# Renaming the vector engine's helper that forms the low half of a float32r split, at its definition and its call sites

A Trainium2 kernel in raw Bass, reviewed for correctness before it was run.

## The reference

~~~python
import numpy as np
import jax
import jax.numpy as jnp
def _softmax(x, axis=-1):
    return jax.nn.softmax(x, axis=axis)
def _gelu(x):
    return jax.nn.gelu(x, approximate=True)
def _silu(x):
    return jax.nn.silu(x)
def _sigmoid(x):
    return jax.nn.sigmoid(x)
def _layernorm(x, axis=-1, eps=1e-05):
    m = jnp.mean(x, axis=axis, keepdims=True)
    v = jnp.var(x, axis=axis, keepdims=True)
    return (x - m) / jnp.sqrt(v + eps)
def _scatter_add(tgt, idx, src, axis=0):
    return tgt.at[idx].add(src)
def _segment_sum(src, seg, n):
    return jax.ops.segment_sum(src, seg, n)
kernel_name = 'mk_recurrent_d1_jaxref_r4_507147'
def setup_inputs(seed: int=0):
    np.random.seed(seed)
    _w = jnp.asarray
    def _L0_attn_setup():
        import jax, jax.numpy as jnp
        import numpy as np
        import math
        NUM_RFS = 256
        DIM = 256
        OUT_DIM = 256
        B, S = (4, 512)
        def _rfs(xw, ab, AB, gs):
            dot_products = jnp.einsum('...d,rd->...r', xw, ab[:, None] * gs)
            correction = (0.5 * jnp.sum(xw * xw, axis=-1))[..., None] * (ab * ab)
            return 1.0 / math.sqrt(NUM_RFS) * AB * jnp.exp(dot_products - correction)
        key = jax.random.key(seed)
        k1, k2, k3, k4 = jax.random.split(key, 4)
        x = jax.random.normal(k1, (B, S, DIM), dtype=jnp.float32) * 0.03
        input_weights = jax.random.normal(k2, (OUT_DIM, DIM), dtype=jnp.float32) * 0.03
        xis = jax.random.uniform(k3, (NUM_RFS,), dtype=jnp.float32) * 0.5
        proj_matrix = jax.random.normal(k4, (NUM_RFS, DIM), dtype=jnp.float32)
        return {'x': x, 'input_weights': input_weights, 'xis': xis, 'proj_matrix': proj_matrix}
    _L0_attn_in = _L0_attn_setup()
    def _L0_ffn_setup():
        import jax, jax.numpy as jnp
        import numpy as np
        D_IN, D_HID = (256, 1024)
        def _ternary(key, shape):
            return jax.random.randint(key, shape, -1, 2).astype(jnp.float32)
        def _tlin(x, w, s):
            return jnp.einsum('bsi,oi->bso', x, w) * s
        key = jax.random.key(seed)
        ks = jax.random.split(key, 12)
        inv = lambda fan: 1.0 / np.sqrt(fan).astype(np.float32)
        return {'x': jax.random.normal(ks[0], (4, 512, D_IN), dtype=jnp.float32), 'w1_w': _ternary(ks[1], (D_HID, D_IN)), 'w1_s': jax.random.uniform(ks[2], (D_HID,), dtype=jnp.float32) * inv(D_IN), 'w2_w': _ternary(ks[3], (D_HID, D_IN)), 'w2_s': jax.random.uniform(ks[4], (D_HID,), dtype=jnp.float32) * inv(D_IN), 'h1_w': _ternary(ks[5], (D_HID, D_HID)), 'h1_s': jax.random.uniform(ks[6], (D_HID,), dtype=jnp.float32) * inv(D_HID), 'h2_w': _ternary(ks[7], (D_HID, D_HID)), 'h2_s': jax.random.uniform(ks[8], (D_HID,), dtype=jnp.float32) * inv(D_HID), 'w3_w': _ternary(ks[9], (D_IN, D_HID)), 'w3_s': jax.random.uniform(ks[10], (D_IN,), dtype=jnp.float32) * inv(D_HID)}
    _L0_ffn_in = _L0_ffn_setup()
    _d = {'L0_attn_x': _L0_attn_in['x'], 'L0_attn_input_weights': _L0_attn_in['input_weights'], 'L0_attn_xis': _L0_attn_in['xis'], 'L0_attn_proj_matrix': _L0_attn_in['proj_matrix'], 'L0_ffn_w1_w': _L0_ffn_in['w1_w'], 'L0_ffn_w1_s': _L0_ffn_in['w1_s'], 'L0_ffn_w2_w': _L0_ffn_in['w2_w'], 'L0_ffn_w2_s': _L0_ffn_in['w2_s'], 'L0_ffn_h1_w': _L0_ffn_in['h1_w'], 'L0_ffn_h1_s': _L0_ffn_in['h1_s'], 'L0_ffn_h2_w': _L0_ffn_in['h2_w'], 'L0_ffn_h2_s': _L0_ffn_in['h2_s'], 'L0_ffn_w3_w': _L0_ffn_in['w3_w'], 'L0_ffn_w3_s': _L0_ffn_in['w3_s']}
    _x0 = _d['L0_attn_x']
    _d['L0_attn_x'] = jax.random.normal(jax.random.fold_in(jax.random.key(seed), 1), (8, 1024, 256), dtype=_x0.dtype)
    del _x0
    return _d
def reference(L0_attn_x, L0_attn_input_weights, L0_attn_xis, L0_attn_proj_matrix, L0_ffn_w1_w, L0_ffn_w1_s, L0_ffn_w2_w, L0_ffn_w2_s, L0_ffn_h1_w, L0_ffn_h1_s, L0_ffn_h2_w, L0_ffn_h2_s, L0_ffn_w3_w, L0_ffn_w3_s):
    def _L0_attn_ref(x, input_weights, xis, proj_matrix):
        import jax, jax.numpy as jnp
        import numpy as np
        import math
        NUM_RFS = 256
        DIM = 256
        OUT_DIM = 256
        B, S = (4, 512)
        def _rfs(xw, ab, AB, gs):
            dot_products = jnp.einsum('...d,rd->...r', xw, ab[:, None] * gs)
            correction = (0.5 * jnp.sum(xw * xw, axis=-1))[..., None] * (ab * ab)
            return 1.0 / math.sqrt(NUM_RFS) * AB * jnp.exp(dot_products - correction)
        ab = xis
        AB = jnp.exp(xis)
        weights = _rfs(input_weights, ab, AB, proj_matrix)
        feats = _rfs(x, ab, AB, proj_matrix)
        return jnp.einsum('bsr,or->bso', feats, weights)
    def _L0_ffn_ref(x, w1_w, w1_s, w2_w, w2_s, h1_w, h1_s, h2_w, h2_s, w3_w, w3_s):
        import jax, jax.numpy as jnp
        import numpy as np
        D_IN, D_HID = (256, 1024)
        def _ternary(key, shape):
            return jax.random.randint(key, shape, -1, 2).astype(jnp.float32)
        def _tlin(x, w, s):
            return jnp.einsum('bsi,oi->bso', x, w) * s
        h = jax.nn.silu(_tlin(x, w1_w, w1_s)) * _tlin(x, w2_w, w2_s)
        h = jax.nn.gelu(_tlin(h, h1_w, h1_s), approximate=False)
        h = jax.nn.gelu(_tlin(h, h2_w, h2_s), approximate=False)
        return _tlin(h, w3_w, w3_s)
    x = L0_attn_x
    xn = _layernorm(x, axis=-1)
    s = _L0_attn_ref(xn, L0_attn_input_weights, L0_attn_xis, L0_attn_proj_matrix)
    g = _silu(_L0_ffn_ref(xn, L0_ffn_w1_w, L0_ffn_w1_s, L0_ffn_w2_w, L0_ffn_w2_s, L0_ffn_h1_w, L0_ffn_h1_s, L0_ffn_h2_w, L0_ffn_h2_s, L0_ffn_w3_w, L0_ffn_w3_s))
    x = x + s * g
    return x
_drawn_inputs = setup_inputs
def setup_inputs(seed=0):
    import zlib
    import numpy as np
    out = dict(_drawn_inputs(seed))
    spreads = {}
    factors = {}
    for name, (base, spread) in spreads.items():
        noise = np.random.default_rng([zlib.crc32(name.encode()), seed]).standard_normal(out[name].shape)
        drawn = base * np.exp(spread * noise) if base else spread * noise
        out[name] = jnp.asarray(drawn.astype(out[name].dtype))
    for name, factor in factors.items():
        out[name] = (out[name] * factor).astype(out[name].dtype)
    return out
~~~

## The kernel before

This version passed the check below.

~~~python
from contextlib import ExitStack
import concourse.bass as bass
from concourse import mybir
P = 128
D = 256
H = 1024
R = 256
T = 512
NB = T // P
KD = D // P
KH = H // P
RSQRT_SEED = float(0x5F3759DF)
ALU = mybir.AluOpType
ACT = mybir.ActivationFunctionType
F32 = mybir.dt.float32
F32R = mybir.dt.float32r
I32 = mybir.dt.int32
FF, DOT, H1, H2, USES = "gated", "features", "hidden 1", "hidden 2", 26
FIRST = {FF: 0, H1: 8, DOT: 16, H2: 18}
LATER = {FF: 0, DOT: 8, H1: 10, H2: 18}
NSTAGE = 3
PAIRS = [(2, 3), (6, 7), (0, 1)]
BANK_DOT = (6, 7)
BANK_XT = (6, 7)
BANK_Y = (0, 1)
BANK_Y_LAST = (6, 7, 2, 3)
BANK_S = (4, 5)
BANK_Q = 5
BANK_FLAG = (1, 1, 4)
BANK_PT = 4
BANK_WT = 0
BANK_QW = 1
BANK_DW = 0
BANK_BESIDE = (4, 5, 0)
def use(t, what, m=0):
    return USES * t + (LATER if t else FIRST)[what] + m
def hidden_bank(t, layer, m):
    if t == 0 and layer == 0 and m < len(BANK_BESIDE):
        return BANK_BESIDE[m]
    return (m + 2) % 4
def layer_chunks():
    out = [("w1", k) for k in range(KD)] + [("w2", k) for k in range(KD)]
    out += [("h1", k) for k in range(KH)] + [("h2", k) for k in range(KH)]
    out += [("w3", k) for k in range(0, KH, 4)]
    return out
def build(nc, x, win, proj, cols_in, w3s_in, wT, out):
    NT = x.shape[0] // T
    chunks = layer_chunks()
    n_of = {name: sum(c[0] == name for c in chunks) for name in ("w1", "w2", "h1", "h2", "w3")}
    cover = [n_of["w1"] + n_of["w2"], n_of["h1"], n_of["h2"] + n_of["w3"]]
    upto = [cover[0], cover[0] + cover[1], sum(cover)]
    with ExitStack() as ctx:
        def sb(name, shape, dt=F32):
            return ctx.enter_context(nc.sbuf_tensor(name, shape, dt))
        def sem(name):
            return ctx.enter_context(nc.semaphore(name))
        W = {
            "w1": sb("w1", [P, KD, H], F32R), "w2": sb("w2", [P, KD, H], F32R),
            "h1": sb("h1", [P, KH, H], F32R), "h2": sb("h2", [P, KH, H], F32R),
            "w3": sb("w3", [P, KH, D], F32R),
        }
        PT = sb("PT", [P, 2, KD, R], F32R)
        WS = sb("WS", [P, 2, KD, D], F32R)
        with nc.sbuf_tensor("land", [P, KH, 1024], F32) as land:
            pass
        bufB = sb("bufB", [P, KH, 2, T], F32R)
        A = [sb("bufA", [P, KH, 2, T], F32R), bufB]
        xT = sb("xT", [P, KD, 2, T], F32R)
        F = sb("F", [P, KD, 2, T], F32R)
        qrow = sb("qrow", [P, T])
        stage = sb("stage", [P, NSTAGE, T])
        xin = sb("xin", [P, NB, D])
        res = sb("res", [P, NB, D])
        yt = sb("yt", [P, 2, T])
        WF = sb("WF", [P, KD, D])
        qw = sb("qw", [P, D])
        piece = sb("piece", [P, 2, 256])
        lo = sb("lo", [P, 2, 256], F32R)
        QB = sb("QB", [P, NB, P])
        cols = sb("cols", [P, 34])
        w3s = sb("w3s", [P, D])
        ident = sb("ident", [P, P])
        ones = sb("ones", [P, 1])
        ck = sb("ck", [P, 32])
        ckr = sb("ckr", [P, 3])
        flags = sb("flags", [1, 3], I32)
        st = sb("st", [P, NB, 6])
        mv = sb("mv", [P, NB, 2])
        sm = sb("sm", [P, 4, NB])
        ss = sb("ss", [P, NB])
        ssw = sb("ssw", [P, KD])
        ab2 = sb("ab2", [P, KD])
        amp = sb("amp", [P, 3, KD])
        ps = ctx.enter_context(nc.psum_tensor("ps", [P, 8, T], F32))
        s_par = sem("s_par")
        s_pj = sem("s_pj")
        s_w3s = sem("s_w3s")
        s_wi = sem("s_wi")
        s_x = sem("s_x")
        s_x0 = sem("s_x0")
        s_res = sem("s_res")
        s_out = sem("s_out")
        g_cst = sem("g_cst")
        p_pw = sem("p_pw")
        p_qw = sem("p_qw")
        p_fl = sem("p_fl")
        p_dw = sem("p_dw")
        p_xT = sem("p_xT")
        p_q = sem("p_q")
        p_st = sem("p_st")
        p_y = sem("p_y")
        p_s = sem("p_s")
        a_ck = sem("a_ck")
        a_ab = sem("a_ab")
        a_pj = sem("a_pj")
        a_sqw = sem("a_sqw")
        a_sq = sem("a_sq")
        a_ew = sem("a_ew")
        a_hi = sem("a_hi")
        a_st = sem("a_st")
        a_y = sem("a_y")
        v_c = sem("v_c")
        v_ck = sem("v_ck")
        v_qw = sem("v_qw")
        v_pt = sem("v_pt")
        v_dw = sem("v_dw")
        v_wt = sem("v_wt")
        v_ckr = sem("v_ckr")
        v_fl = sem("v_fl")
        v_xn = sem("v_xn")
        v_qb = sem("v_qb")
        v_qr = sem("v_qr")
        v_xT = sem("v_xT")
        v_b = sem("v_b")
        v_e = sem("v_e")
        v_st = sem("v_st")
        v_y = sem("v_y")
        v_o = sem("v_o")
        lay = ("ff", "h1", "h2", "w3")
        g_raw = {n: [sem(f"g_raw_{n}{i}") for i in range(2)] for n in lay}
        g_lo = {n: sem("g_lo_" + n) for n in lay}
        p_us = {n: sem("p_us_" + n) for n in lay}
        def scale_col(layer, m):
            return cols[:, 8 * layer + m:8 * layer + m + 1]
        xis = cols[:, 32:34]
        def buf(t, layer):
            return A[(3 * t + layer) % 2]
        NS = KH + 2
        flat = [v[:, :, :].rearrange("p a b -> p (a b)") for v in (res, yt)]
        slots = [land[:, k, :] for k in range(KH)] + flat
        s_ck = [sem(f"s_ck{i}") for i in range(NS)]
        slot_of = [0, 1, 2, 3, 4, 5, 6, 7, 0, 1, 2, 3, 4, 5, 6, 7, 4, 5, 6, 7, 8, 9]
        assert len(slot_of) == len(chunks)
        def landed(i):
            return s_ck[slot_of[i]], 16 * slot_of[:i + 1].count(slot_of[i])
        def cuts(t):
            n = T if t + 1 < NT else D
            return [(j, slice(c, c + n)) for j in range(2) for c in range(0, T, n)]
        def y_of(t, b):
            if t + 1 == NT:
                return ps[:, BANK_Y_LAST[b], 0:D]
            return ps[:, BANK_Y[b // 2], (b % 2) * D:(b % 2 + 1) * D]
        def in_slot_before(i):
            return max((j for j in range(i) if slot_of[j] == slot_of[i]), default=None)
        pj = slots[8].rearrange("p (a b) -> p a b", a=4)[:, 0:2, :]
        wi = slots[9].rearrange("p (a b) -> p a b", a=4)[:, 0:2, :]
        QBw = slots[9][:, 2 * D:3 * D].rearrange("p (a b) -> p a b", a=2)
        w_kpm = {n: w.rearrange("(k p) m -> p k m", p=P) for n, w in wT.items()}
        x_t = x.rearrange("(t p b) d -> t p b d", p=P, b=NB)
        o_t = out.rearrange("(t p b) d -> t p b d", p=P, b=NB)
        def in_halves(v):
            return v.rearrange("p (a b) -> p a b", a=2)
        block = ctx.enter_context(nc.Block())
        def chunk_dst(i):
            name, k = chunks[i]
            if name == "w3":
                return W[name][:, k:k + 4, :].rearrange("p a b -> p (a b)")
            return W[name][:, k, :]
        @block.sync
        def _(sp):
            sp.dma_start(xin[:, 0:2, :], x_t[0][:, 0:2, :]).then_inc(s_x0, 16)
            sp.dma_start(xin[:, 2:4, :], x_t[0][:, 2:4, :]).then_inc(s_x, 16)
            sp.dma_start(cols[:, :], cols_in).then_inc(s_par, 16)
            sp.dma_start(pj[:, :, :], proj.rearrange("(a p) d -> p a d", p=P)).then_inc(s_pj, 16)
            sp.dma_start(wi[:, :, :], win.rearrange("(a p) d -> p a d", p=P)).then_inc(s_wi, 16)
            def load_x(t):
                sp.wait_ge(p_xT, KD * t)
                sp.wait_ge(a_sq, NB * t)
                sp.dma_start(xin[:, :, :], x_t[t]).then_inc(s_x, 16)
            for i, (name, k) in enumerate(chunks):
                if slot_of[i] == 8:
                    sp.wait_ge(p_qw, 1)
                    sp.wait_ge(a_sqw, 2)
                if in_slot_before(i) is not None:
                    sp.wait_ge(v_ck, in_slot_before(i) + 1)
                n = 4 if name == "w3" else 1
                sp.dma_start(slots[slot_of[i]].rearrange("p (a b) -> p a b", a=n),
                             w_kpm[name][:, k:k + n, :]).then_inc(landed(i)[0], 16)
                if i + 1 == upto[0]:
                    sp.dma_start(w3s[:, :], w3s_in).then_inc(s_w3s, 16)
                if i + 1 == upto[1] and NT > 1:
                    load_x(1)
            sp.wait_ge(v_ck, len(chunks))
            def store(t):
                for i, (j, c) in enumerate(cuts(t)):
                    b = slice(2 * j + c.start // D, 2 * j + c.stop // D)
                    sp.wait_ge(v_o, 2 * t + i + 1)
                    sp.dma_start(o_t[t][:, b, :], res[:, b, :]).then_inc(s_out, 16)
            for t in range(NT):
                if t:
                    store(t - 1)
                    sp.wait_ge(s_out, 32 * t)
                sp.dma_start(res[:, :, :], x_t[t]).then_inc(s_res, 16)
                if t + 2 < NT:
                    load_x(t + 2)
            store(NT - 1)
            sp.wait_ge(s_out, 32 * (NT - 1) + 16 * len(cuts(NT - 1)))
        @block.gpsimd
        def _(pool):
            pool.memset(ident[:, :], 0.0).then_inc(g_cst, 1)
            pool.memset(ones[:, :], 1.0).then_inc(g_cst, 1)
            pool.wait_ge(g_cst, 2)
            pool.affine_select(out=ident[:, :], in_=ident[:, :], compare_op=ALU.not_equal, fill=1.0,
                               base=0, pattern=[[-1, P]], channel_multiplier=1).then_inc(g_cst, 1)
            def stream(name, t, pieces):
                n0 = t * len(pieces)
                def fetch(c):
                    if n0 + c >= 2:
                        pool.wait_ge(g_lo[name], n0 + c - 1)
                    src = pieces[c][0]
                    slot = piece[:, c % 2, :].rearrange("p (a b) -> p a b", a=src.shape[1])
                    pool.dma_start(slot, src).then_inc(g_raw[name][c % 2], 16)
                fetch(0)
                for c, (_, rounded) in enumerate(pieces):
                    if c + 1 < len(pieces):
                        fetch(c + 1)
                    pool.wait_ge(g_raw[name][c % 2], 16 * ((n0 + c) // 2 + 1))
                    if n0 + c >= 2:
                        pool.wait_ge(p_us[name], n0 + c - 1)
                    a = rounded.shape[1]
                    slot = piece[:, c % 2, :].rearrange("p (a b) -> p a b", a=a)
                    dst = lo[:, c % 2, :].rearrange("p (a b) -> p a b", a=a)
                    pool.tensor_tensor(dst, slot, rounded.bitcast(F32), ALU.subtract).then_inc(g_lo[name], 1)
            def pieces_of(name, m):
                blk = slice(m * P, (m + 1) * P)
                return [(w_kpm[name][:, k:k + 2, blk], W[name][:, k:k + 2, blk])
                        for k in range(0, w_kpm[name].shape[1], 2)]
            pieces = {n: [q for m in range(KH) for q in pieces_of(n, m)] for n in ("h1", "h2")}
            pieces["ff"] = [q for m in range(KH) for n in ("w1", "w2") for q in pieces_of(n, m)]
            pieces["w3"] = [(w_kpm["w3"][:, k:k + 1, :], W["w3"][:, k:k + 1, :])
                            for b in range(NB) for k in range(KH)]
            def load_flag(n):
                pool.wait_ge(v_fl, n + 1)
                return pool.value_load(flags[0:1, n:n + 1])
            rounds = {}
            for t in range(NT + 1):
                if t == 0:
                    rounds[0] = load_flag(0)
                if t < NT:
                    with pool.If(rounds[0] > 0):
                        if t:
                            pool.wait_ge(p_st, USES * t)
                        stream("ff", t, pieces["ff"])
                if t:
                    with pool.If(rounds[2] > 0):
                        pool.wait_ge(p_st, USES * t + (KH if t < NT else 0))
                        stream("w3", t - 1, pieces["w3"])
                if t == NT:
                    break
                if t == 0:
                    rounds[1] = load_flag(1)
                with pool.If(rounds[1] > 0):
                    pool.wait_ge(p_st, use(t, H1))
                    stream("h1", t, pieces["h1"])
                if t == 0:
                    rounds[2] = load_flag(2)
                with pool.If(rounds[2] > 0):
                    pool.wait_ge(p_st, use(t, H2))
                    stream("h2", t, pieces["h2"])
        AHEAD, LAG = 2, 4
        TAKE = {"start": [cover[0]], FF: [1] * KH, H1: [2, 2, 2, 1, 1, 1, 1, 0]}
        assert sum(TAKE[FF]) == cover[1] and sum(TAKE[H1]) == cover[2]
        NORM = [{(1, 0): (0, 1), (1, 1): (2, 3), (1, 2): (4,), (1, 4): (5,), (1, 5): (6,)},
                {(0, 0): (0,), (0, 1): (1,), (0, 2): (2,), (0, 3): (3,), (0, 4): (4,), (0, 6): (5,)}]
        NORM_AT = [(1, 3), (0, 5)]
        TURN = 5
        @block.tensor
        def _(pe):
            def transposes(dst, src, blk):
                for b in range(src.shape[1]):
                    last = pe.transpose(dst[:, b * P:(b + 1) * P], src[:, b, blk * P:(blk + 1) * P], ident[:, :])
                return last
            def load_flag(n):
                pe.wait_ge(v_fl, n + 1)
                return pe.value_load(flags[0:1, n:n + 1])
            def flag_sum(n):
                pe.wait_ge(v_ckr, n + 1)
                pe.matmul(ps[0:1, BANK_FLAG[n], n:n + 1], ckr[:, n:n + 1], ones[:, :],
                          start=True, stop=True).then_inc(p_fl, 1)
            def dot(dst, r, src, n):
                return group(dst, [(PT[:, wh, kd, r * P:(r + 1) * P], src[:, kd, xh, 0:n])
                                   for kd in range(KD) for wh in range(2) for xh in range(2)])
            def turn_x(t):
                pe.wait_ge(v_xn, t + 1)
                if t:
                    pe.wait_ge(v_e, KD * t)
                for kd in range(KD):
                    transposes(ps[:, BANK_XT[kd], :], xin, kd).then_inc(p_xT, 1)
            def turn_norms(t):
                pe.wait_ge(v_qb, t + 1)
                if t:
                    pe.wait_ge(v_o, 2 * (t - 1))
                transposes(ps[:, BANK_Q, :], QB, 0).then_inc(p_q, 1)
            def proceed(dst, terms, begun=0):
                for n, (stat, mov) in enumerate(terms):
                    if n >= begun:
                        pe.matmul(dst, stat, mov, start=(n == 0), stop=False)
            def group(dst, terms, more=(), begun=0):
                proceed(dst, terms[:-1], begun)
                for name, c, piece_terms in more:
                    pe.wait_ge(g_lo[name], c + 1)
                    for stat, mov in piece_terms:
                        mm = pe.matmul(dst, stat, mov, start=False, stop=False)
                    mm.then_inc(p_us[name], 1)
                return pe.matmul(dst, *terms[-1], start=False, stop=True)
            def gated_terms(name, m):
                return [(W[name][:, k, m * P:(m + 1) * P], xT[:, k, xh, :]) for k in range(KD) for xh in range(2)]
            def hidden_terms(name, act, m, ks=range(KH)):
                return [(W[name][:, k, m * P:(m + 1) * P], act[:, k, h, :]) for k in ks for h in range(2)]
            def beside(k, blocks=(0, 1)):
                if k == 0:
                    pe.wait_ge(v_pt, 1)
                    pe.wait_ge(v_qr, 1)
                pe.wait_ge(a_ck, cover[0] + k + 1)
                pe.wait_ge(v_st, k + 1)
                for m in blocks:
                    terms = hidden_terms("h1", buf(0, 0), m, range(k + 1))
                    proceed(ps[:, BANK_BESIDE[m], :], terms[:2 * KH - 1], 2 * k)
            def gated(t, general):
                for m in range(KH):
                    if m == 0 and t:
                        pe.wait_ge(a_st, use(t - 1, H2, 6))
                    elif m == 2 and t:
                        pe.wait_ge(a_st, USES * t)
                    elif m == 2:
                        pe.wait_ge(v_pt, 2)
                        pe.wait_ge(v_qw, 2)
                    elif m >= 3:
                        pe.wait_ge(v_b, KH * t + m - 2)
                    for n, name in enumerate(("w1", "w2")):
                        c = 2 * m + n
                        terms = gated_terms(name, m)
                        more = [("ff", 2 * KH * t + c, [(lo[:, c % 2, k * P:(k + 1) * P], xT[:, k, xh, :])
                                                         for k in range(KD) for xh in range(2)])] if general else []
                        last = group(ps[:, PAIRS[m % 3][n], :], terms, more,
                                     begun=len(terms) - 1 if t == 0 and m < AHEAD else 0)
                    last.then_inc(p_st, 1)
                    if t == 0 and m >= LAG:
                        beside(m - LAG)
            def hidden(t, layer, general):
                name, what, before = (("h1", H1, FF), ("h2", H2, H1))[layer]
                act = buf(t, layer)
                for m in range(KH):
                    first = t == 0 and layer == 0
                    if first and m < 6:
                        pe.wait_ge(v_b, KH)
                    elif m >= 4:
                        pe.wait_ge(a_st, use(t, what, m - 3))
                    elif layer == 1:
                        pe.wait_ge(a_st, use(t, H1, m + 5))
                        if t == 0 and m == 2:
                            pe.wait_ge(v_dw, 2)
                    elif m == 0:
                        pe.wait_ge(v_b, KH * t + 7)
                    elif m >= 2:
                        pe.wait_ge(v_y, 2 * (t - 1) + m - 1)
                    terms = hidden_terms(name, act, m)
                    more = []
                    if general:
                        for kc in range(KH // 2):
                            more.append((name, 4 * KH * t + 4 * m + kc,
                                         [(lo[:, kc % 2, q * P:(q + 1) * P], act[:, 2 * kc + q, h, :])
                                          for q in range(2) for h in range(2)]))
                    if m == 0:
                        pe.wait_ge(v_st, use(t, before, KH))
                    begun = len(terms) - 1 if t == 0 and m < (len(BANK_BESIDE), AHEAD)[layer] else 0
                    group(ps[:, hidden_bank(t, layer, m), :], terms, more, begun).then_inc(p_st, 1)
                    if t == 0 and layer == 1 and m == TURN and NT > 1:
                        turn_x(1)
                        turn_norms(1)
            def down(t, general):
                act = buf(t, 2)
                for b in range(NB):
                    tok = slice(b * P, (b + 1) * P)
                    dst = y_of(t, b)
                    terms = [(act[:, k, h, tok], W["w3"][:, k, :]) for k in range(KH) for h in range(2)]
                    begun = 0
                    if b == 0 and t + 1 == NT:
                        begun = len(terms) - 2
                        pe.wait_ge(a_st, USES * NT)
                        pe.wait_ge(v_st, USES * NT - 1)
                        proceed(dst, terms[:begun])
                    if b == 0:
                        pe.wait_ge(v_st, USES * (t + 1))
                        if t + 1 < NT:
                            pe.wait_ge(v_b, KH * (t + 1) + 6)
                    more = [("w3", NB * KH * t + KH * b + k, [(act[:, k, h, tok], lo[:, k % 2, :]) for h in range(2)])
                            for k in range(KH)] if general else []
                    last = group(dst, terms, more, begun)
                    if b % 2 or t + 1 == NT:
                        last.then_inc(p_y, 1)
            def mix(t):
                for b in range(NB):
                    if b == 0:
                        pe.wait_ge(v_st, use(t, DOT, KD))
                        if t == 0:
                            pe.wait_ge(v_wt, 2)
                        else:
                            pe.wait_ge(v_o, 2 * t)
                    if b == 2 and t + 1 < NT:
                        pe.wait_ge(v_qr, t + 2)
                    tok = slice(b * P, (b + 1) * P)
                    terms = [(F[:, r, h, tok], WS[:, g, r, :]) for r in range(KD) for h in range(2) for g in range(2)]
                    last = group(ps[:, BANK_S[b // 2], (b % 2) * D:(b % 2 + 1) * D], terms)
                    if b % 2:
                        last.then_inc(p_s, 1)
            def either(flag, layer):
                with pe.If(flag > 0):
                    layer(True)
                with pe.Else():
                    layer(False)
            def turn_weights():
                pe.wait_ge(a_pj, 2)
                for kd in range(KD):
                    last = transposes(ps[:, BANK_PT, kd * R:(kd + 1) * R], pj, kd)
                last.then_inc(p_pw, 1)
                pe.wait_ge(s_wi, 16)
                for kd in range(KD):
                    last = transposes(ps[:, BANK_WT, kd * D:(kd + 1) * D], wi, kd)
                last.then_inc(p_pw, 1)
            def turn_weight_norms():
                pe.wait_ge(v_qw, 1)
                transposes(ps[:, BANK_QW, D:2 * D], QBw, 0).then_inc(p_qw, 1)
            def dots(t):
                for r in range(KD):
                    dot(ps[:, BANK_DOT[r], :], r, xT, T).then_inc(p_st, 1)
            pe.wait_ge(g_cst, 3)
            turn_weights()
            turn_x(0)
            rounds = {}
            for t in range(NT + 1):
                if t < NT:
                    pe.wait_ge(v_xT, 2 * (t + 1))
                    if t == 0:
                        for m in range(AHEAD):
                            for n, name in enumerate(("w1", "w2")):
                                pe.wait_ge(a_ck, n_of["w1"] * (n + 1))
                                proceed(ps[:, PAIRS[m][n], :], gated_terms(name, m)[:-1])
                        flag_sum(0)
                        turn_norms(0)
                        rounds[0] = load_flag(0)
                        turn_weight_norms()
                    either(rounds[0], lambda general: gated(t, general))
                if t:
                    either(rounds[2], lambda general: down(t - 1, general))
                if t == NT:
                    break
                if t:
                    pe.wait_ge(v_b, KH * (t + 1))
                    dots(t)
                else:
                    pe.wait_ge(v_b, 6)
                    for k in range(KH - LAG):
                        beside(k, [2])
                    for k in range(KH - LAG, KH):
                        if k == KH - 2:
                            flag_sum(1)
                        beside(k, (0, 1, 2))
                    rounds[1] = load_flag(1)
                either(rounds[1], lambda general: hidden(t, 0, general))
                if t == 0:
                    dots(t)
                    pe.wait_ge(a_st, use(t, H1, 7))
                    for r in range(KD):
                        dot(ps[:, BANK_DW, r * D:(r + 1) * D], r, F, D).then_inc(p_dw, 1)
                    flag_sum(2)
                    for m in range(AHEAD):
                        terms = hidden_terms("h2", buf(0, 1), m)
                        before = 2 * (KH - 1) if m == 0 else 0
                        pe.wait_ge(a_ck, upto[1] + n_of["h2"])
                        pe.wait_ge(v_st, use(0, H1, KH - 1))
                        dst = ps[:, hidden_bank(0, 1, m), :]
                        proceed(dst, terms[:before])
                        pe.wait_ge(v_st, use(0, H1, KH))
                        proceed(dst, terms[:-1], before)
                if t and t + 1 < NT:
                    turn_x(t + 1)
                    turn_norms(t + 1)
                if t:
                    mix(t)
                if t == 0:
                    rounds[2] = load_flag(2)
                either(rounds[2], lambda general: hidden(t, 1, general))
                if t == 0:
                    mix(t)
        @block.scalar
        def _(act):
            at = iter(range(len(chunks)))
            def take(n):
                for i in [next(at) for _ in range(n)]:
                    act.wait_ge(*landed(i))
                    act.activation(chunk_dst(i), slots[slot_of[i]], ACT.Identity).then_inc(a_ck, 1)
            def to_stage(i, bank, func, scale=1.0):
                act.wait_ge(p_st, i + 1)
                if i >= NSTAGE:
                    act.wait_ge(v_st, i - NSTAGE + 1)
                act.activation(stage[:, i % NSTAGE, :], ps[:, bank, :], func, scale=scale).then_inc(a_st, 1)
            def squares(dst, src, scratch, signal, before):
                if before:
                    act.wait_ge(signal, before)
                act.activation(ps[:, BANK_Q, scratch:scratch + D], src, ACT.Square, accum_out=dst).then_inc(signal, 1)
            def high(dst, full):
                act.activation(dst, full, ACT.Identity).then_inc(a_hi, 1)
            def norms(t):
                act.wait_ge(v_xn, t + 1)
                if t:
                    act.wait_ge(v_qb, t)
                    act.wait_ge(v_o, 2 * (t - 1))
                    act.wait_ge(v_qr, t)
                for b in range(NB):
                    squares(ss[:, b:b + 1], xin[:, b, :], 0, a_sq, NB * t + b)
            def features(t):
                for r in range(KD):
                    act.wait_ge(v_e, KD * t + r + 1)
                    full = stage[:, use(t, DOT, r) % NSTAGE, :]
                    act.activation(full, full, ACT.Exp).then_inc(a_st, 1)
            def hidden(t, layer):
                for m in range(KH):
                    if t == 0 and layer == 0:
                        take(TAKE[H1][m])
                    to_stage(use(t, (H1, H2)[layer], m), hidden_bank(t, layer, m), ACT.Gelu, scale_col(2 + layer, m))
                    if (layer, m) == NORM_AT[t > 0] and t + 1 < NT:
                        norms(t + 1)
            act.wait_ge(s_par, 16)
            act.activation(amp[:, 0, :], xis, ACT.Exp).then_inc(a_ab, 1)
            act.wait_ge(s_pj, 16)
            for a in range(KD):
                act.activation(pj[:, a, :], pj[:, a, :], ACT.Copy, scale=xis[:, a:a + 1]).then_inc(a_pj, 1)
            act.wait_ge(s_wi, 16)
            for a in range(KD):
                squares(ssw[:, a:a + 1], wi[:, a, :], D, a_sqw, a)
            take(3)
            for kd in range(KD):
                act.wait_ge(p_xT, kd + 1)
                high(xT[:, kd, 0, :], ps[:, BANK_XT[kd], :])
            take(TAKE["start"][0] - 3)
            norms(0)
            act.wait_ge(p_pw, 1)
            high(PT[:, 0, :, :], in_halves(ps[:, BANK_PT, :]))
            act.wait_ge(p_pw, 2)
            high(F[:, :, 0, 0:D], in_halves(ps[:, BANK_WT, :]))
            for t in range(NT + 1):
                if t < NT:
                    for m in range(KH):
                        if t == 0:
                            take(TAKE[FF][m])
                        to_stage(use(t, FF, m), PAIRS[m % 3][0], ACT.Silu, scale_col(0, m))
                        if t == 0:
                            for k in ([m - 1] if m else []) + ([m] if m == KH - 1 else []):
                                act.wait_ge(v_b, k + 1)
                                high(buf(0, 0)[:, k, 0, :], stage[:, use(0, FF, k) % NSTAGE, :])
                if t:
                    for i, (j, c) in enumerate(cuts(t - 1)):
                        act.wait_ge(v_y, 2 * (t - 1) + i + 1)
                        act.activation(yt[:, j, c], yt[:, j, c], ACT.Silu).then_inc(a_y, 1)
                if t == NT:
                    break
                if t:
                    features(t)
                hidden(t, 0)
                if t == 0:
                    features(t)
                    for r in range(KD):
                        act.wait_ge(v_dw, r + 1)
                        act.activation(WF[:, r, :], WF[:, r, :], ACT.Exp).then_inc(a_ew, 1)
                hidden(t, 1)
        @block.vector
        def _(dve):
            chained = [0]
            def link(ins):
                chained[0] += 1
                ins.then_inc(v_c, 1)
                dve.wait_ge(v_c, chained[0])
            at = iter(range(len(chunks)))
            def take(n):
                for i in [next(at) for _ in range(n)]:
                    dve.wait_ge(a_ck, i + 1)
                    slot = slots[slot_of[i]]
                    dve.scalar_tensor_tensor(out=slot, in0=slot, scalar=1.0,
                                             in1=chunk_dst(i).bitcast(F32), op0=ALU.mult, op1=ALU.not_equal,
                                             accum_out=ck[:, i:i + 1]).then_inc(v_ck, 1)
                    if i + 1 in upto:
                        n = upto.index(i + 1)
                        dve.wait_ge(v_ck, i + 1)
                        dve.reduce_sum(ckr[:, n:n + 1], ck[:, upto[n] - cover[n]:upto[n]],
                                       mybir.AxisListType.X).then_inc(v_ckr, 1)
                        waiting.append(n)
            waiting = []
            def give_flag():
                n = waiting.pop()
                dve.wait_ge(p_fl, n + 1)
                dve.tensor_copy(flags[0:1, n:n + 1], ps[0:1, BANK_FLAG[n], n:n + 1]).then_inc(v_fl, 1)
            def split(hi, rest, full):
                link(dve.tensor_copy(hi, full))
                return dve.tensor_tensor(rest, full, hi.bitcast(F32), ALU.subtract)
            def norm_cols(dst, sums):
                for b in range(dst.shape[1]):
                    last = dve.tensor_scalar(dst[:, b, :], sums[:, b:b + 1].to_broadcast([P, P]), -0.5, None, ALU.mult)
                return last
            def exponent(out, prods, r, norm):
                return dve.scalar_tensor_tensor(out=out, in0=norm, scalar=ab2[:, r:r + 1], in1=prods,
                                                op0=ALU.mult, op1=ALU.add)
            def stats(t, b):
                if t == 0 and b == 0:
                    dve.wait_ge(s_x0, 16)
                elif b == (0 if t else 2):
                    dve.wait_ge(s_x, 16 * (t + 1))
                link(dve.bn_stats(st[:, b, :], xin[:, b, :]))
                return dve.bn_aggr(mv[:, b, :], st[:, b, :])
            def rstd():
                var, y, u = sm[:, 0, :], sm[:, 1, :], sm[:, 2, :]
                link(dve.tensor_scalar(var, mv[:, :, 1], 1e-5, None, ALU.add))
                link(dve.tensor_scalar(y.bitcast(I32), var.bitcast(I32), 1, None, ALU.logical_shift_right))
                link(dve.tensor_scalar(y.bitcast(I32), y.bitcast(I32), -1.0, RSQRT_SEED, ALU.mult, ALU.add))
                for _ in range(3):
                    link(dve.scalar_tensor_tensor(out=u, in0=y, scalar=-0.5, in1=y, op0=ALU.mult, op1=ALU.mult))
                    link(dve.tensor_tensor(u, u, var, ALU.mult))
                    link(dve.scalar_tensor_tensor(out=y, in0=u, scalar=1.5, in1=y, op0=ALU.add, op1=ALU.mult))
            def normalise(t, b):
                return dve.tensor_scalar(xin[:, b, :], xin[:, b, :], mv[:, b, 0:1], sm[:, 1, b:b + 1],
                                         ALU.subtract, ALU.mult)
            def part(t, n):
                if n < 4:
                    last = stats(t, n)
                    if n == 3:
                        link(last)
                elif n == 4:
                    rstd()
                    for b in range(NB):
                        last = normalise(t, b)
                    last.then_inc(v_xn, 1)
                elif n == 5:
                    dve.wait_ge(a_sq, NB * (t + 1))
                    if t:
                        dve.wait_ge(p_q, t)
                    norm_cols(QB, ss).then_inc(v_qb, 1)
                elif n == 6:
                    norm_row(t)
                    turned(t)
            def rest(n, hi, lo_part, full):
                dve.wait_ge(a_hi, n + 1)
                return dve.tensor_tensor(lo_part, full, hi.bitcast(F32), ALU.subtract)
            def turned(t):
                for kd in range(KD):
                    dve.wait_ge(p_xT, KD * t + kd + 1)
                    if t == 0:
                        rest(kd, xT[:, kd, 0, :], xT[:, kd, 1, :], ps[:, BANK_XT[kd], :]).then_inc(v_xT, 1)
                        continue
                    split(xT[:, kd, 0, :], xT[:, kd, 1, :], ps[:, BANK_XT[kd], :]).then_inc(v_xT, 1)
            def norm_row(t):
                dve.wait_ge(p_q, t + 1)
                dve.tensor_copy(qrow[:, :], ps[:, BANK_Q, :]).then_inc(v_qr, 1)
            def final(t):
                dve.wait_ge(s_res, 16 * (t + 1))
                for i, (j, c) in enumerate(cuts(t)):
                    dve.wait_ge(a_y, 2 * t + i + 1)
                    dve.wait_ge(p_s, 2 * t + j + 1)
                    link(dve.tensor_tensor(yt[:, j, c], yt[:, j, c], ps[:, BANK_S[j], c], ALU.mult))
                    o = res[:, 2 * j:2 * j + 2, :].rearrange("p a b -> p (a b)")[:, c]
                    dve.tensor_tensor(o, o, yt[:, j, c], ALU.add).then_inc(v_o, 1)
            def exponents(t):
                for r in range(KD):
                    i = use(t, DOT, r)
                    dve.wait_ge(p_st, i + 1)
                    dve.wait_ge(v_st, i - NSTAGE + 1)
                    exponent(stage[:, i % NSTAGE, :], ps[:, BANK_DOT[r], :], r, qrow[:, :]).then_inc(v_e, 1)
            def features(t):
                for r in range(KD):
                    i = use(t, DOT, r)
                    dve.wait_ge(a_st, i + 1)
                    split(F[:, r, 0, :], F[:, r, 1, :], stage[:, i % NSTAGE, :]).then_inc(v_st, 1)
            def turned_weights(n):
                if n == 0:
                    rest(2, PT[:, 0, :, :], PT[:, 1, :, :], in_halves(ps[:, BANK_PT, :])).then_inc(v_pt, 1)
                elif n == 1:
                    rest(3, F[:, :, 0, 0:D], F[:, :, 1, 0:D], in_halves(ps[:, BANK_WT, :])).then_inc(v_pt, 1)
                elif n == 2:
                    dve.wait_ge(p_qw, 1)
                    dve.tensor_copy(qw[:, :], ps[:, BANK_QW, D:2 * D]).then_inc(v_qw, 1)
            def hidden(t, layer):
                for m in range(KH):
                    i = use(t, (H1, H2)[layer], m)
                    if t == 0 and layer == 0:
                        take(TAKE[H1][m])
                        dve.wait_ge(v_ck, cover[0] + cover[1] + sum(TAKE[H1][:m + 1]))
                    dve.wait_ge(a_st, i + 1)
                    h = buf(t, 1 + layer)
                    split(h[:, m, 0, :], h[:, m, 1, :], stage[:, i % NSTAGE, :]).then_inc(v_st, 1)
                    for n in NORM[t > 0].get((layer, m), ()) if t + 1 < NT else ():
                        part(t + 1, n)
            for n in range(5):
                part(0, n)
            take(2)
            turned(0)
            take(TAKE["start"][0] - 2)
            dve.wait_ge(a_sqw, 2)
            norm_cols(QBw, ssw).then_inc(v_qw, 1)
            part(0, 5)
            for n in range(2):
                turned_weights(n)
            give_flag()
            dve.wait_ge(s_par, 16)
            dve.tensor_tensor(ab2[:, :], xis, xis, ALU.mult)
            norm_row(0)
            turned_weights(2)
            for t in range(NT + 1):
                if t < NT:
                    for m in range(KH):
                        i = use(t, FF, m)
                        if t == 0:
                            take(TAKE[FF][m])
                        full = stage[:, i % NSTAGE, :]
                        dve.wait_ge(a_st, i + 1)
                        dve.scalar_tensor_tensor(out=full, in0=ps[:, PAIRS[m % 3][1], :], scalar=scale_col(1, m),
                                                 in1=full, op0=ALU.mult, op1=ALU.mult).then_inc(v_b, 1)
                        dve.wait_ge(v_b, KH * t + m + 1)
                        h = buf(t, 0)
                        if t:
                            split(h[:, m, 0, :], h[:, m, 1, :], full).then_inc(v_st, 1)
                        for k in ([m - 1] if m else []) + ([m] if m == KH - 1 else []) if t == 0 else []:
                            if k == KH - 1:
                                give_flag()
                            rest(4 + k, h[:, k, 0, :], h[:, k, 1, :],
                                 stage[:, use(0, FF, k) % NSTAGE, :]).then_inc(v_st, 1)
                if t:
                    dve.wait_ge(s_w3s, 16)
                    for i, (j, c) in enumerate(cuts(t - 1)):
                        dve.wait_ge(p_y, 2 * (t - 1) + i + 1)
                        for b in range(c.start // D, c.stop // D):
                            last = dve.tensor_tensor(yt[:, j, b * D:(b + 1) * D], y_of(t - 1, 2 * j + b),
                                                     w3s[:, :], ALU.mult)
                        last.then_inc(v_y, 1)
                if t == NT:
                    final(t - 1)
                    break
                if t:
                    exponents(t)
                    final(t - 1)
                    features(t)
                hidden(t, 0)
                if t == 0:
                    exponents(t)
                    dve.wait_ge(p_dw, 2)
                    for r in range(KD):
                        exponent(WF[:, r, :], ps[:, BANK_DW, r * D:(r + 1) * D], r, qw[:, :]).then_inc(v_dw, 1)
                    dve.wait_ge(a_ab, 1)
                    link(dve.tensor_scalar(amp[:, 1, :], amp[:, 0, :], 1.0 / 16.0, None, ALU.mult))
                    link(dve.tensor_tensor(amp[:, 2, :], amp[:, 1, :], amp[:, 1, :], ALU.mult))
                    give_flag()
                    features(t)
                if t and t + 1 < NT:
                    part(t + 1, 6)
                if t == 0:
                    for r in range(KD):
                        dve.wait_ge(a_ew, r + 1)
                        w = WF[:, r, :]
                        link(dve.tensor_scalar(w, w, amp[:, 2, r:r + 1], None, ALU.mult))
                        split(WS[:, 0, r, :], WS[:, 1, r, :], w).then_inc(v_wt, 1)
                hidden(t, 1)
def kernel(**inputs):
    import numpy as np
    import concourse.bacc as bacc
    from concourse.bass_utils import run_bass_kernel_spmd as run
    a = {k.removeprefix("L0_"): np.asarray(v) for k, v in inputs.items()}
    x = a["attn_x"]
    def by_partition(v):
        return v.reshape(-1, P).T
    arrays = {
        "in_x": x.reshape(-1, D),
        "in_win": a["attn_input_weights"],
        "in_proj": a["attn_proj_matrix"],
        "in_cols": np.concatenate([by_partition(a[n]) for n in
                                   ("ffn_w1_s", "ffn_w2_s", "ffn_h1_s", "ffn_h2_s", "attn_xis")], axis=1),
        "in_w3s": np.broadcast_to(a["ffn_w3_s"], (P, D)),
    }
    for n in ("w1", "w2", "h1", "h2", "w3"):
        arrays["in_" + n] = a[f"ffn_{n}_w"].T
    arrays = {k: np.ascontiguousarray(v) for k, v in arrays.items()}
    nc = bacc.Bacc("TRN2", target_bir_lowering=False, num_devices=1)
    t = {k: nc.dram_tensor(k, v.shape, mybir.dt.from_np(v.dtype), kind="ExternalInput").ap()
         for k, v in arrays.items()}
    out = nc.dram_tensor("out_0", arrays["in_x"].shape, F32, kind="ExternalOutput").ap()
    build(nc, t["in_x"], t["in_win"], t["in_proj"], t["in_cols"], t["in_w3s"],
          {n: t["in_" + n] for n in ("w1", "w2", "h1", "h2", "w3")}, out)
    r = run(nc, [arrays], core_ids=[0])
    return r.results[0]["out_0"].reshape(x.shape)
~~~

## The change

The vector block has a helper that waits until the scalar engine has rounded an operand to float32r and then subtracts that high half from the full value to get the low half. It was called `rest`, which is also the name of a parameter of `split`. The edit renames it `low` at its definition and at the calls for the turned inputs, the turned weights and the first trip's gated hidden blocks. The emitted instructions, their order and their semaphores are meant to stay as they were.

~~~diff
--- before.py
+++ after.py
@@ -656,16 +656,16 @@
                     norm_cols(QB, ss).then_inc(v_qb, 1)
                 elif n == 6:
                     norm_row(t)
                     turned(t)
-            def rest(n, hi, lo_part, full):
+            def low(n, hi, lo_part, full):
                 dve.wait_ge(a_hi, n + 1)
                 return dve.tensor_tensor(lo_part, full, hi.bitcast(F32), ALU.subtract)
             def turned(t):
                 for kd in range(KD):
                     dve.wait_ge(p_xT, KD * t + kd + 1)
                     if t == 0:
-                        rest(kd, xT[:, kd, 0, :], xT[:, kd, 1, :], ps[:, BANK_XT[kd], :]).then_inc(v_xT, 1)
+                        low(kd, xT[:, kd, 0, :], xT[:, kd, 1, :], ps[:, BANK_XT[kd], :]).then_inc(v_xT, 1)
                         continue
                     split(xT[:, kd, 0, :], xT[:, kd, 1, :], ps[:, BANK_XT[kd], :]).then_inc(v_xT, 1)
             def norm_row(t):
                 dve.wait_ge(p_q, t + 1)
@@ -690,11 +690,11 @@
                     dve.wait_ge(a_st, i + 1)
                     split(F[:, r, 0, :], F[:, r, 1, :], stage[:, i % NSTAGE, :]).then_inc(v_st, 1)
             def turned_weights(n):
                 if n == 0:
-                    rest(2, PT[:, 0, :, :], PT[:, 1, :, :], in_halves(ps[:, BANK_PT, :])).then_inc(v_pt, 1)
+                    low(2, PT[:, 0, :, :], PT[:, 1, :, :], in_halves(ps[:, BANK_PT, :])).then_inc(v_pt, 1)
                 elif n == 1:
-                    rest(3, F[:, :, 0, 0:D], F[:, :, 1, 0:D], in_halves(ps[:, BANK_WT, :])).then_inc(v_pt, 1)
+                    low(3, F[:, :, 0, 0:D], F[:, :, 1, 0:D], in_halves(ps[:, BANK_WT, :])).then_inc(v_pt, 1)
                 elif n == 2:
                     dve.wait_ge(p_qw, 1)
                     dve.tensor_copy(qw[:, :], ps[:, BANK_QW, D:2 * D]).then_inc(v_qw, 1)
             def hidden(t, layer):
@@ -739,9 +739,9 @@
                             split(h[:, m, 0, :], h[:, m, 1, :], full).then_inc(v_st, 1)
                         for k in ([m - 1] if m else []) + ([m] if m == KH - 1 else []) if t == 0 else []:
                             if k == KH - 1:
                                 give_flag()
-                            rest(4 + k, h[:, k, 0, :], h[:, k, 1, :],
+                            low(4 + k, h[:, k, 0, :], h[:, k, 1, :],
                                  stage[:, use(0, FF, k) % NSTAGE, :]).then_inc(v_st, 1)
                 if t:
                     dve.wait_ge(s_w3s, 16)
                     for i, (j, c) in enumerate(cuts(t - 1)):
~~~

## The check

The check is the build for the chip, then a run in the instruction-level simulator with its race detector on. The run must end, and the outputs must be finite and agree with the reference within bounds. The ways it can end:

A. it passes
B. a data race: two accesses to the same memory (SBUF, PSUM or DRAM) that nothing orders, a PSUM bank conflict among them
C. a semaphore race: a wait that different increments can meet, or an increment or clear that is not ordered with a wait and can change what the wait sees
D. deadlock or hang: instructions wait on each other for ever, whether the build finds the cycle, the simulator stops, or the run times out
E. NaN or inf turns up in an output or on the way
F. wrong values: finite, but they differ from the reference by more than the check allows
G. a read of memory that was never written or still holds another tile's data, or an access out of bounds
H. the build refuses the kernel: no space, an operand or instruction that the hardware rules do not allow, or a check of the builder such as low-precision accumulation
I. the chip stops the program with an error

## The review, before the run

The edit touches only Python names inside the vector block, so the first risk is a call left behind or a name captured.

**Call sites.** The old text calls the helper `rest(` in four places. They are `rest(kd, xT...)` in `turned`, `rest(2, PT...)` and `rest(3, F...)` in `turned_weights`, and `rest(4 + k, ...)` in the first trip's gated loop. All four become `low(`.

The only `rest` left is the parameter in `def split(hi, rest, full)`, used in `dve.tensor_tensor(rest, full, ...)`. It is local, so it resolves to the argument as before. No stale call can raise a NameError.

**Capture.** No other `low` exists in `build` or the vector block. The SBUF tensor is `lo` and the helper's parameter is `lo_part`, so neither is shadowed. `turned` and `turned_weights` look `low` up when called, and it is defined before `part(0, 0)` runs. Arguments and their order are unchanged at every call.

**Semaphore `a_hi`.** The scalar engine's `high` adds one each time. There are two for `xT`, one for `PT`, one for `F`, then eight for `buf(0, 0)`, making 12 in that order. `low` waits for `n + 1`, which gives 1 and 2, then 3, 4, then 5 to 12. Each wait names its own producer.

**PSUM banks under `low`.**
- For `xT`, the vector engine waits on `p_xT`, then on `a_hi`, so the scalar read of bank 6 or 7 has ended before the vector read of that bank starts.
- For `PT` (bank 4) and `WT` (bank 0), the `a_hi` wait covers `p_pw` transitively. The scalar engine may read bank 0 while the vector engine reads bank 4.
- The Trainium skill's page "PSUM — Partial Sum Buffer" says two engines collide only on the same bank and quadrant. These banks differ.
- Reuse is held: bank 4 by `pe.wait_ge(v_pt, 1)` in `beside`, and bank 0 by `pe.wait_ge(v_pt, 2)` at `m == 2` of `gated`.

**Stage slots.** For `t == 0`, `use(0, FF, k)` is `k`, so block `k` sits in slot `k % 3`. `to_stage(i)` waits for `v_st` at least `i - 2`, meaning that `low` for block `i - 3` has ended. `high` waits for `v_b` at `k + 1`, and the vector engine passed the same wait before calling `low`. The slot's full value is stable for both readers.

**Cycle check.** At trip `m`, the scalar engine needs `v_st >= m - 2`. The vector engine supplies that in its own trip `m - 2`, which needs `a_st` at `m - 1`. The lag closes no loop.

At the last trip, `low` for block 6 brings `v_st` to 7 before `give_flag`. `flag_sum(1)` stands before `beside(6, ...)` and needs `v_ckr` at 2, produced by that trip's `take`. Then `low` for block 7 gives `v_st` 8 for `beside(7)`. This is the placement of the earlier version.

**Later trips.** For `t > 0`, `turned` and the gated loop go through `split`, which links its two instructions with `v_c`. `low` is not called there.

**Shapes, dtypes and memory.** `hi.bitcast(F32)` and the destinations are untouched. No tensor, DMA, bank or allocation changes, so space and initialisation are as they were.

**Numerics.** The subtraction is the same expression with the same operand order, so the high and low halves are unchanged.

**Least trusted place.** It is the multi-line call `low(4 + k, ...)`, whose second line keeps its old indentation. Inside the parentheses Python ignores that, and `.then_inc(v_st, 1)` still attaches to the returned instruction.

The instruction stream is the one that already passed, and no suspicion remains open.

Chances: A 97%, B 0.5%, C 0.3%, D 0.5%, E 0.2%, F 0.5%, G 0.2%, H 0.6%, I 0.2%.

Forecast: A.

## The result

The version passed the check.

## Why

The change renames one Python helper in the vector block. The version before passed the check, and this one passed too. The evidence therefore asks one question: does every use of the name still reach the same function with the same arguments?

**Call sites.** The old text calls the helper in four places: once in `turned`, twice in `turned_weights`, once in the first trip's gated loop. All four now read `low(`, with arguments in the old order. Had one call kept `rest(`, nothing in the vector block or in `build` would have bound that name, and Python would have stopped while the program was being built.

**The surviving name.** `def split(hi, rest, full)` keeps its parameter, and its body uses it in `dve.tensor_tensor(rest, full, hi.bitcast(F32), ALU.subtract)`. That name was always local to `split`. Renaming only the signature would have left the body without a binding.

**The new name.** Nothing else in `build` is called `low`; the nearest are the tensor `lo` and the argument `lo_part`. A name already taken, such as `part`, would have replaced another helper. `turned` and `turned_weights` look `low` up when they run, and `for n in range(5):` comes after all the definitions.

**The count on `a_hi`.** `dve.wait_ge(a_hi, n + 1)` is unchanged. The scalar engine calls `high` twice for `xT`, once for `PT`, once for `F`, and eight times for `buf(0, 0)`: 12 increments. The vector engine passes `n` of 0 and 1, then 2, then 3, then `4 + k` for `k` from 0 to 7, so it waits for 1 to 12 in the same order. A helper call with `n` one too small would let the vector engine read a high half not yet written.

**PSUM reads.** The wait on `a_hi` puts the scalar engine's read of a bank before the vector engine's read of it. Reuse is held by three waits:
- Banks 6 and 7: `pe.wait_ge(v_xT, 2 * (t + 1))` stands before the early gated products.
- Bank 4: `pe.wait_ge(v_pt, 1)`.
- Bank 0: `pe.wait_ge(v_pt, 2)`.

The signals for these are attached to what `low` returns. Losing the `return` in the helper would have broken `.then_inc` at every call.

**Stage slots.** In the first trip block `k` sits in slot `k % 3`. `act.wait_ge(v_st, i - NSTAGE + 1)` keeps the scalar engine from refilling a slot until `low` for block `i - 3` has signalled. The `.then_inc(v_st, 1)` on the continuation line still closes the same expression, although that line was not re-indented.

**What is not settled.** The two emitted instruction streams were not compared (not run). That they are identical is read from the code. The pass also does not show which of the waits above are needed, since no run with one left out is shown.

## On a chip

By the code, the rename emits the same instructions, so it adds no chip risk of its own. Whatever the earlier version left open on a chip stays open, such as whether the chip's float32r rounding gives the high halves the simulator gives; nothing shown covers that. The Trainium skill's page "PSUM — Partial Sum Buffer" says that two engines accessing one bank and quadrant at the same time raise an error on the chip, reads included; the code answers with its semaphore waits, and no chip run is shown.

## The review in hindsight

The forecast was right. The deciding step was listing all four old calls, matching each to a `low(` in the change, and then accounting for the one `rest` that remained: "It is local, so it resolves to the argument as before." That closed one failure a rename invites, a use left behind or wrongly renamed. The search for another `low` closed the reverse case.

There is one small gap. Under PSUM banks the review says "Reuse is held" and quotes waits for banks 4 and 0, but gives none for banks 6 and 7, which `low` also reads for `xT`. The gated products for `m` equal to 1 write those banks. The wait that covers them is `pe.wait_ge(v_xT, 2 * (t + 1))`, ahead of the `AHEAD` loop. The omission did not affect the forecast, since the ordering is the same as in the version that passed.

## What to carry to other kernels

For a rename inside a kernel builder, list every use of the old name, decide for each whether it meant the helper or a local parameter, and check that the new name is not bound already in the same scope, in an enclosing one, or inside a function that calls the helper. Then check that the returned instruction still carries its semaphore increment at each call. If names, arguments, order and increments all match, the code gives no reason to expect semaphore counts other than those of the version that passed; comparing the two emitted instruction streams would show it.
